# State-space sequence layer followed by a routed mixture-of-experts feed-forward

A Trainium2 kernel in raw Bass, and a series of changes to it. Each change is traced through the code, then its result is given.

The kernel handles 16 tiles of 128 tokens: a loop over tiles runs the state-space mixer, routes each token to 6 of 32 experts, and GpSimd scatters the token rows into per-expert lists in the DRAM tensor `lists`. A table built from the expert counts then gives each expert a first tile `base` and a tile count `n`. In the expert phase the sync engine loads row tiles into the four-slot `x_ring`, the tensor engine applies the expert's two weight matrices, the vector engine copies the result to the four-slot `y_ring`, and GpSimd stores it in `results` and reloads the two weight buffers `w_exp`. In the last phase GpSimd gathers six rows per token from `results`, the sync engine loads the residual plus the shared part from `h3_dram`, and the vector engine combines them for the output. Engines and DMAs are ordered by explicit semaphores with running counts, some seeded so that the first ring slots count as free.

## The inputs

The reference program's inputs, by name, type and shape:

~~~text
x: float32 [8, 256, 64, 2]
L0_tok_log_dt: float32 [256]
L0_tok_B_ri: float32 [256, 64, 2]
L0_tok_inv_A_real: float32 [256, 64]
L0_tok_A_imag: float32 [256, 64]
L0_attn_w_in: float32 [2048, 512]
L0_attn_w_param: float32 [2064, 512]
L0_attn_w_out: float32 [512, 1024]
L0_ffn_Wr: float32 [32, 512]
L0_ffn_br: float32 [32]
L0_ffn_W1: float32 [32, 256, 512]
L0_ffn_W2: float32 [32, 512, 256]
L0_ffn_Ws1: float32 [512, 512]
L0_ffn_Ws2: float32 [512, 512]
~~~

## The kernel

This version passes the check below. Parts that the changes do not touch are left out, as marked.

~~~python
import numpy as np
import concourse.bass as bass
from concourse import mybir
from contextlib import ExitStack
F32 = mybir.dt.float32
I32 = mybir.dt.int32
U32 = mybir.dt.uint32
ALU = mybir.AluOpType
ACT = mybir.ActivationFunctionType
AX = mybir.AxisListType
P = 128
NB, NH, D = 8, 256, 512
NT = NB * NH // P
J = 8
HEADS, DS, DH = 16, 64, 64
NCK = 16
KT = D // P
EXP, MH, TOPK, GROUPS, GTOP = 32, 256, 6, 8, 4
GSZ = EXP // GROUPS
SCALE = 2.5
EPS = 1e-5
CAP = NT * P + P
def wait_alone(engine, sem, value, counted):
    engine.wait_ge(sem, value)
    if not isinstance(value, int):
        engine.sem_inc(counted, 1)
class Steps:
    def __init__(self, engine, sem, per_tile=0, counted=None):
        self.engine, self.sem, self.per_tile, self.counted = engine, sem, per_tile, counted
        self.base, self.n = 0, 0
    def start(self, tile):
        self.base, self.n = tile * self.per_tile, 0
    def link(self, instruction, alone=False):
        self.n += 1
        instruction.then_inc(self.sem, 1)
        if alone:
            wait_alone(self.engine, self.sem, self.base + self.n, self.counted)
        else:
            self.engine.wait_ge(self.sem, self.base + self.n)
    def end(self):
        assert self.n == self.per_tile, (self.n, self.per_tile)
def build(nc, t):
    ctx = ExitStack()
    with ctx:
        def sb(name, shape, dt=F32):
            return ctx.enter_context(nc.sbuf_tensor(name, shape, dt))
        def sem(name):
            return ctx.enter_context(nc.semaphore(name))
# ... lines 49 to 115 left out
        bank = [ctx.enter_context(nc.psum_tensor(f"bank{i}", [P, 512], F32)) for i in range(8)]
        lists = nc.dram_tensor("expert_rows", [EXP * CAP, D], F32, kind="Internal").ap()
        results = nc.dram_tensor("expert_results", [NT * P * TOPK + P, D], F32, kind="Internal").ap()
        h3_dram = nc.dram_tensor("h_and_shared", [NT, P, D], F32, kind="Internal").ap()
# ... lines 120 to 123 left out
        s_out = sem("out_stored")
        s_h3 = sem("h3_stored")
        s_scat = sem("rows_scattered")
        k_const = sem("constants_ready")
        pool_step = sem("pool_prologue_step")
# ... lines 129 to 148 left out
        block = ctx.enter_context(nc.Block())
        waited_dve, waited_pool, waited_sp, waited_pe = (sem(n) for n in ("waited_dve", "waited_pool", "waited_sp", "waited_pe"))
        pre = bx[:, 0:5 * P].rearrange("p (k x) -> p k x", k=5)
        tmp = rd[:, :, :].rearrange("p (a b) i -> p a (b i)", a=16)
# ... lines 153 to 157 left out
        w_exp = [w_bx[:, par, :] for par in range(2)]
        w1 = [w_exp[par][:, 0:KT * MH].rearrange("p (k m) -> p k m", k=KT) for par in range(2)]
        w2 = [w_exp[par][:, KT * MH:].rearrange("p (k d) -> p k d", k=MH // P) for par in range(2)]
        x_ring, y_ring = w_bx[:, 2, :], w_bx[:, 3, :]
        xs, xsT, hu = xn[:, :], xT, us[:, 0:2, :]
        comb = [w_c[:, :, :].rearrange("p k n -> p (k n)"), w_r[:, :, :].rearrange("p k n -> p (k n)")]
        zeros_ready, zeros_in = sem("zeros_ready"), sem("zeros_stored")
        counts_done, tiles_ready, table_done, table_ready = (sem(n) for n in ("counts_done", "tiles_ready", "table_done", "table_ready"))
        tb_step = sem("table_step")
        w_first, w_in = sem("first_experts_loaded"), [sem(f"expert_weights_loaded{i}") for i in range(2)]
        x_in, xs_ready, trx_done, xsT_ready = (sem(n) for n in ("x_tile_loaded", "xs_ready", "xs_transposed", "xsT_ready"))
        h_done, relu_step, hu_ready = (sem(n) for n in ("h_done", "relu_step", "hu_ready"))
        y2_done, y_ready, y_out, y_free = (sem(n) for n in ("expert_y_done", "expert_y_ready", "expert_y_stored", "y_slots_freed"))
        gate_ready, pick_step = sem("gates_ready"), sem("pick_step")
        pick_ready, got_h3 = sem("picks_ready"), [sem(f"h3_loaded{i}") for i in range(2)]
# ... lines 173 to 175 left out
        RING = 4
        def expert_of(engine, e):
            return (engine.value_load(table[0:1, bass.ds(e, 1)], min_val=0, max_val=NT * TOPK + EXP),
                    engine.value_load(table[0:1, bass.ds(EXP + e, 1)], min_val=1, max_val=NT))
        def list_row(engine, e, i):
            return engine.value_load(table[0:1, bass.ds(2 * EXP + e * NT + i, 1)], min_val=0, max_val=EXP * CAP - P)
        def result_row(engine, e, i):
            return engine.value_load(table[0:1, bass.ds((2 + NT) * EXP + e * NT + i, 1)], min_val=0, max_val=NT * P * TOPK)
        def slot_of(tile):
            return bass.ds((tile % RING) * D, D)
        @block.sync
        def _(sp):
            sp.dma_start(pre, t["s4d"]).then_inc(s_pre, 16)
            sp.dma_start(c_in[:, :, :], t["c_tiles"][0]).then_inc(s_cin, 16)
            for dst, name in ((w_dt, "w_dt"), (w_bx, "w_bx"), (w_c, "w_c"), (w_r, "w_r")):
                sp.dma_start(dst[:, :, :], t[name]).then_inc(s_wf, 16)
            for dst, name in ((w_o, "w_o"), (w_rt, "w_rt"), (w_s1, "w_s1"), (w_s2, "w_s2")):
                sp.dma_start(dst[:, :, :], t[name]).then_inc(s_ws, 16)
            sp.dma_start(brow[:, :], t["br"]).then_inc(s_ws, 16)
            def load_c(g):
                wait_alone(sp, w_ready, g, waited_sp)
                sp.dma_start(c_in[:, :, :], tile_of(t["c_tiles"], g)).then_inc(s_cin, 16)
            def store_h3(g):
                wait_alone(sp, h3_ready, g + 1, waited_sp)
                sp.dma_start(tile_of(h3_dram, g), h2[:, :]).then_inc(s_h3, 16)
            sp.wait_ge(zeros_ready, 1)
            with sp.Fori(0, EXP) as e:
                sp.dma_start(lists.rearrange("(e r) d -> e r d", e=EXP)[bass.ds(e, 1), 0:P, :].rearrange("o r d -> (o r) d"),
                             x2T[:, :, :].rearrange("p k t -> p (k t)")).then_inc(zeros_in, 16)
            load_c(1)
            load_c(2)
            with sp.Fori(1, NT - 2) as g:
                load_c(g + 2)
                store_h3(g - 1)
            store_h3(NT - 3)
            store_h3(NT - 2)
            sp.wait_ge(res_done, 2 * NT)
            for par in range(2):
                sp.dma_start(w_exp[par], t["experts"][par]).then_inc(w_first, 16)
            store_h3(NT - 1)
            sp.wait_ge(table_ready, 1)
            sp.wait_ge(s_scat, 16 * TOPK * NT)
            sp.sem_inc(xs_ready, RING)
            sp.sem_inc(x_in, 16)
            def load_x(row, tile):
                wait_alone(sp, xs_ready, tile + 1, waited_sp)
                wait_alone(sp, x_in, 16 * (tile + 1), waited_sp)
                sp.dma_start(x_ring[:, slot_of(tile)], lists[bass.ds(row, P), :]).then_inc(x_in, 16)
            with sp.Fori(0, EXP) as e:
                base, n = expert_of(sp, e)
                with sp.Fori(0, n) as i:
                    load_x(list_row(sp, e, i), base + i)
            base, n = expert_of(sp, EXP - 1)
            load_x(0, sp.snap(base + n))
            sp.wait_ge(s_h3, 16 * NT)
            def load_h3(g, par):
                sp.dma_start(comb[par][:, 6 * D:7 * D], tile_of(h3_dram, g)).then_inc(got_h3[par], 16)
            def store_out(pair, par):
                wait_alone(sp, o_ready, 2 * pair + par + 1, waited_sp)
                for c in range(NB):
                    sp.dma_start(out_tiles[c][bass.ds((2 * pair + par) * 16, 16), :],
                                 comb[par][16 * c:16 * c + 16, 7 * D:8 * D]).then_inc(o_out[par], 16)
            for par in range(2):
                load_h3(par, par)
            with sp.Fori(0, NT // 2 - 1) as pair:
                for par in range(2):
                    store_out(pair, par)
                    load_h3(2 * pair + 2 + par, par)
            for par in range(2):
                store_out(NT // 2 - 1, par)
            for par in range(2):
                sp.wait_ge(o_out[par], 16 * NB * NT // 2)
        @block.gpsimd
        def _(pool):
            step = Steps(pool, pool_step)
            for m in (ident, m_gt, m_le, m_lt, ones):
                pool.memset(m[:, :], 0.0 if m is ident else 1.0)
            pool.memset(diag[:, :], 1.0)
            pool.memset(macc[:, :], 0.0)
            pool.iota(iota[:, :], pattern=[[1, EXP]], base=0, channel_multiplier=0,
                      allow_small_or_imprecise_dtypes=True)
            step.link(pool.memset(wd[:, :, :, :, :, :], 0.0))
            pool.affine_select(out=ident[:, :], in_=ident[:, :], compare_op=ALU.not_equal, fill=1.0,
                               base=0, pattern=[[-1, P]], channel_multiplier=1)
            pool.affine_select(out=m_gt[:, :], in_=m_gt[:, :], compare_op=ALU.is_gt, fill=0.0,
# ... lines 261 to 269 left out
            def front(g):
                fs = Steps(pool, fp_step, 7, waited_pool)
                fs.start(g)
                pool.wait_ge(s_cin, (g + 1) * 16)
                if not (isinstance(g, int) and g == 0):
                    wait_alone(pool, hgen_done, g, waited_pool)
                C = lambda i: c_in[:, i, :].rearrange("p (j c) -> p j c", j=J)
                Q = lambda i: q[:, i, bass.ds(g * J, J)].unsqueeze(2).broadcast_to([P, J, NB])
# ... lines 278 to 284 left out
                W = lambda i: w0[:, i, :, :].unsqueeze(3).broadcast_to([P, J, NB, 8])
                Z = lambda i: z64[:, i, bass.ds(g * J, J), :].unsqueeze(2).broadcast_to([P, J, NB, 8])
                T = lambda i: tp[:, i, :].rearrange("p (j c a) -> p j c a", j=J, c=NB)
                for i, (za, zb, op) in enumerate(((0, 1, ALU.subtract), (1, 0, ALU.add))):
                    pool.tensor_tensor(T(0), W(0), Z(za), ALU.mult)
                    fs.link(pool.tensor_tensor(T(1), W(1), Z(zb), ALU.mult))
                    for hh in range(2):
                        lanes = slice(64 * hh, 64 * hh + 64)
                        V = lambda k: tp[lanes, k, :].rearrange("p (j m par) -> p j par m", j=J, par=2)
# ... lines 294 to 299 left out
            def dt_tri(g):
                pool.wait_ge(dt_ready, g + 1)
                if not (isinstance(g, int) and g == 0):
                    pool.wait_ge(y_done, 2 * g)
                pool.tensor_tensor(rd[:, :, :], m_le[:, :].unsqueeze(1).broadcast_to([P, NCK, P]),
                                   dr[:, 3, :].unsqueeze(2).broadcast_to([P, NCK, P]), ALU.mult).then_inc(rd_ready, 1)
            def causal(g):
                for k in range(4):
                    wait_alone(pool, e_ready, 4 * g + k + 1, waited_pool)
                    part = rd[:, 4 * k:4 * k + 4, :]
                    pool.affine_select(out=part, in_=part, compare_op=ALU.is_ge, fill=0.0, base=0,
                                       pattern=[[0, 4], [1, P]], channel_multiplier=-1).then_inc(em_ready, 1)
            def scatter(g):
                wait_alone(pool, slot_ready, g + 1, waited_pool)
                for k in range(TOPK):
                    pool.indirect_dma_start(
                        out=lists, out_offset=bass.IndirectOffsetOnAxis(ap=slot_now[:, k:k + 1], axis=0),
                        in_=xn2[:, :], in_offset=None).then_inc(s_scat, 16)
                pool.wait_ge(s_scat, 16 * TOPK * (g + 1))
            pool.wait_ge(z_ready, 1)
            front(0)
            def iteration(g, first=False, last=False):
                if not last:
                    front(g + 1)
                dt_tri(g)
                causal(g)
                if not first:
                    scatter(g - 1)
            iteration(0, first=True)
            pool.wait_ge(zeros_in, 16 * EXP)
            with pool.Fori(1, NT - 1) as g:
                iteration(g)
            iteration(NT - 1, last=True)
            scatter(NT - 1)
            pool.wait_ge(table_ready, 1)
            pool.sem_inc(y_free, RING - 1)
            def store_y(e, i, tile):
                row = result_row(pool, e, i)
                pool.wait_ge(y_out, 16 * tile)
                pool.sem_inc(y_free, 1)
                wait_alone(pool, y_ready, tile + 2, waited_pool)
                pool.dma_start(results[bass.ds(row, P), :], y_ring[:, slot_of(tile)]).then_inc(y_out, 16)
            with pool.Fori(0, EXP // 2 - 1) as pair:
                for par in range(2):
                    e = 2 * pair + par
                    base, n = expert_of(pool, e)
                    with pool.Fori(0, n) as i:
                        store_y(e, i, base + i)
                    pool.dma_start(w_exp[par], t["experts"][bass.ds(e + 2, 1)].rearrange("o p n -> (o p) n")).then_inc(w_in[par], 16)
            for e in (EXP - 2, EXP - 1):
                base, n = expert_of(pool, e)
                with pool.Fori(0, n) as i:
                    store_y(e, i, base + i)
            wait_alone(pool, y_out, 16 * (base + n), waited_pool)
            def gather(pair, par):
                wait_alone(pool, pick_ready, 2 * pair + par + 1, waited_pool)
                for k in range(TOPK):
                    pool.indirect_dma_start(out=comb[par][:, D * k:D * k + D], out_offset=None, in_=results[0:NT * P * TOPK, :],
                                            in_offset=bass.IndirectOffsetOnAxis(ap=pick[:, par, k:k + 1], axis=0)).then_inc(got[par], 16)
            with pool.Fori(0, NT // 2) as pair:
                for par in range(2):
                    gather(pair, par)
        @block.scalar
        def _(act):
            nc.scalar.preload_act_table_set("natural_log_exp_and_others")
            act.wait_ge(s_pre, 16)
            act.activation(tmp[:, 0, :], pre[:, 0, :], ACT.Exp)
            act.activation(tmp[:, 1, :], pre[:, 2, :], ACT.Exp).then_inc(s_exps, 1)
            def front_h(g):
                act.wait_ge(hgen_done, g + 1)
                src = bank[6][:, :].rearrange("p (j hh c a) -> p j hh c a", j=J, hh=2, c=NB)
                for hh in range(2):
                    for a in range(KT):
                        last = act.activation(xT[:, a, :].rearrange("p (c hh j) -> p hh c j", hh=2, j=J)[:, hh],
                                              src[:, :, hh, :, a].rearrange("p j c -> p c j"), ACT.Copy)
                last.then_inc(hT_ready, 1)
            def front_x(g):
                act.wait_ge(xnT_done, g + 1)
                act.activation(xT[:, :, :], bank[6][:, :].rearrange("p (k t) -> p k t", k=KT), ACT.Copy).then_inc(xnT_ready, 1)
            def copy_bx(g, k):
                act.wait_ge(bx_done, 4 * g + k + 1)
                act.activation(bx_hd[:, :, 4 * k:4 * k + 4], bank[1 + k % 2][:, :].rearrange("p (h t) -> p t h", h=4),
                               ACT.Copy).then_inc(bx_copied, 1)
            def main(g, tail):
# ... lines 384 to 417 left out
            def tail_a(g):
                act.wait_ge(lsum_ready, g + 1)
                act.activation(s_rt[:, 1, :], s_rt[:, 0, :], ACT.Exp, scale=-1.0).then_inc(rexp2_ready, 1)
                act.wait_ge(up_done, g + 1)
                ts = Steps(act, ta_step, 1)
                ts.start(g)
                ts.link(act.activation(us[:, :, :], bank[3][:, :].rearrange("p (k t) -> p k t", k=KT), ACT.Relu))
                ts.end()
                act.activation(us[:, :, :], us[:, :, :], ACT.Square).then_inc(us_ready, 1)
            def copy_st(g):
                act.wait_ge(st_done, g + 1)
                act.activation(st[:, :, :], bank[0][0:DS, :].rearrange("p (c h) -> p c h", c=NB), ACT.Copy).then_inc(st_ready, 1)
            front_h(0)
            front_x(0)
            def iteration(g, first=False, last=False):
                main(g, not first)
                if not last:
                    front_h(g + 1)
                copy_st(g)
                if not last:
                    front_x(g + 1)
            iteration(0, first=True)
            act.wait_ge(zeros_in, 16 * EXP)
            with act.Fori(1, NT - 1) as g:
                iteration(g)
            iteration(NT - 1, last=True)
# ... lines 444 to 446 left out
            def copy_x(tile):
                act.wait_ge(trx_done, tile + 1)
                act.activation(xsT[:, :, :], bank[2][:, :].rearrange("p (k t) -> p k t", k=KT), ACT.Copy).then_inc(xsT_ready, 1)
            act.wait_ge(table_ready, 1)
            copy_x(0)
            with act.Fori(0, EXP) as e:
                base, n = expert_of(act, e)
                with act.Fori(0, n) as i:
                    tile = act.snap(base + i)
                    for m in range(2):
                        act.wait_ge(h_done, 2 * tile + m + 1)
                        act.activation(hu[:, m, :], bank[m][:, 0:P], ACT.Relu).then_inc(relu_step, 1)
                        act.wait_ge(relu_step, 2 * tile + m + 1)
                        act.activation(hu[:, m, :], hu[:, m, :], ACT.Square).then_inc(hu_ready, 1)
                    copy_x(tile + 1)
        @block.vector
        def _(dve):
            step = Steps(dve, dve_pre)
            L = step.link
# ... lines 466 to 468 left out
            T = lambda i: tmp[:, i, :]
# ... lines 470 to 497 left out
            def cmul(link, o, a, b, s, minus=False):
                tt(s[0], a[0], b[0], ALU.mult)
                tt(s[1], a[1], b[1], ALU.mult)
                tt(s[2], a[0], b[1], ALU.mult)
                link(tt(s[3], a[1], b[0], ALU.mult))
                tt(o[0], s[0], s[1], ALU.subtract)
                link(tt(o[1], s[2], s[3], ALU.add))
# ... lines 505 to 574 left out
            def front_ln(g):
                dve.wait_ge(htok_done, g + 1)
                dve.tensor_copy(h_new[:, :], bank[6][:, :]).then_inc(hnew_step, 1)
                dve.wait_ge(hnew_step, g + 1)
                layernorm(g, 0, h_new[:, :], xn[:, :], xn_ready)
            def dt_in(g):
                ms = Steps(dve, mv_step, 2)
                ms.start(g)
                dve.tensor_copy(h_cur[:, :], h_new[:, :])
                dve.wait_ge(dtraw_done, g + 1)
                sc = tv[:, 0:P].rearrange("p (k j) -> p k j", j=J)
                ms.link(tt(sc, bank[0][:, 0:P].rearrange("p (k j) -> p k j", j=J),
                           diag[:, :].unsqueeze(1).broadcast_to([P, NCK, J]), ALU.mult))
                ms.link(dve.tensor_reduce(dr[:, 0, :], sc, AX.X, ALU.add))
                stt(dr[:, 1, :], dr[:, 0, :], -1.0, dr[:, 0, :], ALU.mult, ALU.min).then_inc(dtin_ready, 1)
                ms.end()
            def dt_out(g):
                dve.wait_ge(sp_ready, g + 1)
                stt(dr[:, 3, :], dr[:, 0, :], 0.0, dr[:, 2, :], ALU.max, ALU.add).then_inc(dt_ready, 1)
            gstep = sem("silu_step")
            def silu(g):
                for b in range(2):
                    dve.wait_ge(rexp_ready, 2 * g + b + 1)
                    gs = Steps(dve, gstep, 4)
                    gs.base = g * 4 + 2 * b
                    part = gt[:, 4 * b:4 * b + 4, :]
                    gs.link(ts_(part, part, 1.0, None, ALU.add))
                    gs.link(dve.reciprocal(part, part))
                    tt(part, part, bank[1 + b][:, :].rearrange("p (q t) -> p q t", q=4), ALU.mult).then_inc(g_ready, 1)
# ... lines 604 to 620 left out
            def gate_y(g):
                for b in range(2):
                    dve.wait_ge(y_done, 2 * g + b + 1)
                    part = gt[:, :, 64 * b:64 * b + 64]
                    tt(part, part, bank[1 + b][:, :].rearrange("p (t q) -> p q t", q=8), ALU.mult).then_inc(yg_ready, 1)
            h2_step = sem("h2_step")
            def main_out(g, tail):
                dve.wait_ge(out_done, g + 1)
                if tail:
                    dve.wait_ge(s_h3, 16 * g)
                tt(h2[:, :], h_cur[:, :], bank[7][:, :], ALU.add).then_inc(h2_step, 1)
                dve.wait_ge(h2_step, g + 1)
                if tail:
                    dve.wait_ge(s_scat, 16 * TOPK * g)
                layernorm(g, 1, h2[:, :], xn2[:, :], xn2_ready)
            NS = 21
            def route(g):
                rs_ = Steps(dve, tv_step, NS, waited_dve)
                rs_.start(g)
                K = rs_.link
# ... lines 641 to 680 left out
            def place(g):
                rs_ = Steps(dve, rank_step, 3)
                rs_.start(g)
                dve.wait_ge(rank_done, g + 1)
                rs_.link(tt(oh[:, 1, :, :], oh[:, 0, :, :],
                            bank[7][:, 0:EXP].unsqueeze(1).broadcast_to([P, TOPK, EXP]), ALU.mult))
                rs_.link(dve.tensor_reduce(posf[:, 0:TOPK], oh[:, 1, :, :], AX.X, ALU.add))
                rs_.link(stt(slot_now[:, :], tixf[:, 1, 0:TOPK], float(CAP), posf[:, 0:TOPK], ALU.mult, ALU.add))
                rs_.end()
                dve.tensor_copy(chosen[:, bass.ds(g, 1), 0:TOPK].rearrange("p a k -> p (a k)"), tixf[:, 1, 0:TOPK])
                dve.tensor_copy(place_in[:, bass.ds(g, 1), 0:TOPK].rearrange("p a k -> p (a k)"), posf[:, 0:TOPK])
                tt(macc[:, :], macc[:, :], msk[:, :], ALU.add).then_inc(slot_ready, 1)
            def shared(g):
                dve.wait_ge(down_done, g + 1)
                tt(h2[:, :], h2[:, :], bank[3][:, :], ALU.add).then_inc(h3_ready, 1)
# ... lines 696 to 700 left out
            def iteration(g, first=False, last=False):
                dt_in(g)
                if not last:
                    v_gen(g + 1)
                dt_out(g)
                silu(g)
                if not first:
                    route(g - 1)
                chunks(g)
                if not first:
                    shared(g - 1)
                if not last:
                    front_ln(g + 1)
                if not first:
                    place(g - 1)
                gate_y(g)
                main_out(g, not first)
# ... lines 718 to 725 left out
            B = tb.link
# ... lines 727 to 748 left out
            def copy_x(tile):
                dve.wait_ge(x_in, 16 * (tile + 2))
                dve.wait_ge(trx_done, tile)
                dve.tensor_copy(xs, x_ring[:, slot_of(tile)]).then_inc(xs_ready, 1)
# ... lines 753 to 755 left out
            with dve.Fori(0, EXP) as e:
                base, n = expert_of(dve, e)
                with dve.Fori(0, n) as i:
                    tile = dve.snap(base + i)
                    copy_x(tile + 1)
                    dve.wait_ge(y_free, tile + 1)
                    dve.wait_ge(y2_done, tile + 1)
                    dve.tensor_copy(y_ring[:, slot_of(tile)], bank[3][:, :]).then_inc(y_ready, 1)
            def picks(g, par):
                ps = Steps(dve, pick_step, 3)
                ps.start(g)
                now = lambda kept: kept[:, bass.ds(g, 1), 0:TOPK].rearrange("p a k -> p (a k)")
                ps.link(tt(oh[:, 0, :, :], iota[:, :].unsqueeze(1).broadcast_to([P, TOPK, EXP]),
                           now(chosen).unsqueeze(2).broadcast_to([P, TOPK, EXP]), ALU.is_equal))
                ps.link(tt(oh[:, 1, :, :], oh[:, 0, :, :], behind[:, :].unsqueeze(1).broadcast_to([P, TOPK, EXP]), ALU.mult))
                ps.link(dve.tensor_reduce(posf[:, 0:TOPK], oh[:, 1, :, :], AX.X, ALU.add))
                ps.end()
                tt(pick[:, par, :], posf[:, 0:TOPK], now(place_in), ALU.add).then_inc(pick_ready, 1)
                dve.tensor_copy(gnow[:, par, :], gate[:, bass.ds(g, 1), 0:TOPK].rearrange("p a k -> p (a k)")).then_inc(gate_ready, 1)
            def combine(pair, par, last=False):
                g = 2 * pair + par
                cs = Steps(dve, comb_step, TOPK - 1)
                cs.start(g)
                dve.wait_ge(gate_ready, g + 1)
                dve.wait_ge(got_h3[par], 16 * (pair + 1))
                dve.wait_ge(got[par], 16 * TOPK * (pair + 1))
                wait_out(pair, par)
                o = comb[par][:, 7 * D:8 * D]
                for k in range(TOPK):
# ... lines 785 to 789 left out
                ins.then_inc(o_ready, 1)
                if not last:
                    dve.wait_ge(o_ready, g + 1)
                    picks(g + 2, par)
            def wait_out(pair, par):
                if isinstance(pair, int) and pair == 0:
                    return
                dve.wait_ge(o_out[par], 16 * NB * pair)
            for par in range(2):
                picks(par, par)
            for par in range(2):
                combine(0, par)
            with dve.Fori(1, NT // 2 - 1) as pair:
                for par in range(2):
                    combine(pair, par)
            for par in range(2):
                combine(NT // 2 - 1, par, last=True)
        @block.tensor
        def _(pe):
            def hgen(g):
                pe.wait_ge(v_ready, g + 1)
                pe.wait_ge(w_ready, g + 1)
                for j in range(J):
                    for par in range(2):
                        for i in range(2):
                            mm = pe.matmul(bank[6][64 * par:64 * par + 64, 64 * j:64 * j + 64], vz[:, i, j, :],
                                           wd[:, i, j, :, par, :], start=(i == 0), stop=(i == 1))
                mm.then_inc(hgen_done, 1)
            def four_transposes(dst, src, done):
                for k in range(KT):
                    mm = pe.transpose(dst[:, P * k:P * k + P], src(k), ident[:, :])
                mm.then_inc(done, 1)
            def tr_h(g):
                pe.wait_ge(hT_ready, g + 1)
                four_transposes(bank[6], lambda k: xT[:, k, :], htok_done)
            def tr_x(g):
                pe.wait_ge(xn_ready, g + 1)
                four_transposes(bank[6], lambda k: xn[:, P * k:P * k + P], xnT_done)
            def project(dst, w, cols, n, done):
                for m in range(n):
                    for k in range(KT):
                        mm = pe.matmul(dst[:, P * m:P * m + P], w[:, k, cols + P * m:cols + P * m + P], xT[:, k, :],
                                       start=(k == 0), stop=(k == KT - 1))
                mm.then_inc(done, 1)
            def projections(g, tail):
                pe.wait_ge(xnT_ready, g + 1)
                if not (isinstance(g, int) and g == 0):
                    pe.wait_ge(st_ready, g)
                project(bank[0], w_dt, 0, 1, dtraw_done)
                for k in range(4):
                    if k < 2:
                        if not (isinstance(g, int) and g == 0):
                            pe.wait_ge(yg_ready, 2 * g - 1 + k)
                    else:
# ... lines 844 to 853 left out
            def tr_x2(g):
                pe.wait_ge(xn2_ready, g + 1)
                if not (isinstance(g, int) and g == 0):
                    pe.wait_ge(h3_ready, g)
                four_transposes(bank[3], lambda k: xn2[:, P * k:P * k + P], x2T_done)
            def experts_in(g, dtin):
                pe.wait_ge(x2T_ready, g + 1)
                if dtin is not None:
                    pe.wait_ge(dtin_ready, dtin)
                for k in range(KT):
                    mm = pe.matmul(bank[0][:, 0:EXP], x2T[:, k, :], w_rt[:, k, :], start=(k == 0), stop=(k == KT - 1))
                mm.then_inc(logits_done, 1)
                for m in range(KT):
                    for k in range(KT):
                        mm = pe.matmul(bank[3][:, P * m:P * m + P], w_s1[:, k, P * m:P * m + P], x2T[:, k, :],
                                       start=(k == 0), stop=(k == KT - 1))
                mm.then_inc(up_done, 1)
            def decays(g, tail):
                pe.wait_ge(dt_ready, g + 1)
# ... lines 873 to 876 left out
                for b in range(2):
                    if not (isinstance(g, int) and g == 0):
                        pe.wait_ge(p_ready, 4 * g - 1 + b)
                    pe.matmul(bank[4 + b][0:DS, :], ones[:, 0:DS], rd_half[:, 4 * b:4 * b + 4, 1, :],
# ... lines 881 to 887 left out
            def scores(g):
                for k in range(4):
# ... lines 890 to 893 left out
                    for i in range(4):
                        mm = pe.transpose(bank[1 + k % 2][:, P * i:P * i + P], bx_ck[:, 4 * k + i, :], ident[:, :])
                    mm.then_inc(bxtr_done, 1)
                for k in range(4):
                    if k < 2:
# ... lines 899 to 901 left out
                    for i in range(4):
                        ck = 4 * k + i
                        mm = pe.matmul(bank[4 + k % 2][:, P * i:P * i + P], bx_ck[0:DS, ck, :], ct_ck[:, ck // 2, ck % 2, :],
                                       start=True, stop=True)
                    mm.then_inc(scores_done, 1)
            def experts_out(g):
                pe.wait_ge(us_ready, g + 1)
                for k in range(KT):
                    mm = pe.matmul(bank[3][:, :], us[:, k, :], w_s2[:, k, :], start=(k == 0), stop=(k == KT - 1))
                mm.then_inc(down_done, 1)
            def states(g):
                pe.wait_ge(xp_ready, 4 * g + 4)
                pe.wait_ge(decay_ready, g + 1)
                for c in range(NB):
                    mm = pe.matmul(bank[0][0:DS, DH * c:DH * c + DH], bd[:, c, :], xp[:, 2 * c, :], start=True, stop=True)
                mm.then_inc(st_done, 1)
            def outputs(g):
                pe.wait_ge(st_ready, g + 1)
# ... lines 920 to 922 left out
                for b in range(2):
                    pe.wait_ge(p_ready, 4 * g + 2 * b + 2)
                    for n in range(8):
                        ck = 8 * b + n
                        for par in range(2):
                            dst = bank[1 + b][64 * par:64 * par + 64, 64 * n:64 * n + 64]
                            mm = pe.matmul(dst, xp[:, ck, :], rd_par[:, ck, par], start=True, stop=(ck % 2 == 0))
                            if ck % 2:
                                mm = pe.matmul(dst, st[:, ck // 2, :], ct_par[:, ck, par], start=False, stop=True)
                    mm.then_inc(y_done, 1)
            def ranks(g):
                pe.wait_ge(mask_ready, g + 1)
                pe.matmul(bank[7][:, 0:EXP], m_lt[:, :], msk[:, :], start=True, stop=False)
                pe.matmul(bank[7][:, 0:EXP], ones[:, :], macc[:, :], start=False, stop=True).then_inc(rank_done, 1)
            def project_out(g, tail):
                pe.wait_ge(yg_ready, 2 * g + 2)
                if tail:
                    pe.wait_ge(slot_ready, g)
                for k in range(8):
                    mm = pe.matmul(bank[7][:, :], gt[:, k, :], w_o[:, k, :], start=(k == 0), stop=(k == 7))
                mm.then_inc(out_done, 1)
            pe.wait_ge(k_const, 1)
            hgen(0)
# ... lines 946 to 949 left out
            def iteration(g, first=False, last=False):
                projections(g, not first)
                if not first:
                    experts_in(g - 1, g + 1)
                decays(g, not first)
                if not last:
                    hgen(g + 1)
                scores(g)
                if not first:
                    experts_out(g - 1)
                if not last:
                    tr_h(g + 1)
                states(g)
                if not last:
                    tr_x(g + 1)
                if not first:
                    ranks(g - 1)
                outputs(g)
                project_out(g, not first)
            iteration(0, first=True)
            with pe.Fori(1, NT - 1) as g:
                iteration(g)
            iteration(NT - 1, last=True)
            tr_x2(NT - 1)
            pe.wait_ge(st_ready, NT)
            experts_in(NT - 1, None)
            ranks(NT - 1)
            experts_out(NT - 1)
            pe.wait_ge(slot_ready, NT)
            pe.matmul(bank[7][0:EXP, 0:P], macc[:, :], ones[:, :], start=True, stop=True).then_inc(counts_done, 1)
            pe.wait_ge(tiles_ready, 1)
            cnt, ntile = tv[0:EXP, 0:P], tv[0:EXP, P:P + EXP]
            pe.matmul(bank[6][:, 0:EXP], cnt, m_lt[0:EXP, 0:EXP], start=True, stop=True)
            for k, (a, b) in enumerate(((ntile, m_lt), (ntile, ident), (cnt[:, 0:EXP], ident))):
                mm = pe.matmul(bank[5][0:EXP, EXP * k:EXP * k + EXP], a, b[0:EXP, 0:EXP], start=True, stop=True)
            mm.then_inc(table_done, 1)
            def turn_x(tile):
                pe.wait_ge(xs_ready, tile + 1 + RING)
                four_transposes(bank[2], lambda k: xs[:, P * k:P * k + P], trx_done)
            pe.wait_ge(table_ready, 1)
            pe.sem_inc(y_ready, 1)
            turn_x(0)
            pe.wait_ge(w_first, 16 * 2)
            with pe.Fori(0, EXP // 2) as pair:
                for par in range(2):
                    base, n = expert_of(pe, 2 * pair + par)
                    wait_alone(pe, w_in[par], 16 * pair, waited_pe)
                    with pe.Fori(0, n) as i:
                        tile = pe.snap(base + i)
                        pe.wait_ge(xsT_ready, tile + 1)
                        for m in range(2):
                            for k in range(KT):
                                mm = pe.matmul(bank[m][:, 0:P], w1[par][:, k, P * m:P * m + P], xsT[:, k, :],
                                               start=(k == 0), stop=(k == KT - 1))
                            mm.then_inc(h_done, 1)
                        turn_x(tile + 1)
                        pe.wait_ge(y_ready, tile + 1)
                        for m in range(2):
                            pe.wait_ge(hu_ready, 2 * tile + m + 1)
                            mm = pe.matmul(bank[3][:, :], hu[:, m, :], w2[par][:, m, :], start=(m == 0), stop=(m == 1))
                        mm.then_inc(y2_done, 1)
def tile_of(tiles, g):
    if isinstance(g, int):
        return tiles[g]
    return tiles[bass.ds(g, 1)].rearrange("o a b c -> (o a) b c" if len(tiles.shape) == 4 else "o a b -> (o a) b")
_LAYOUTS = ("s4d", "c_tiles", "w_dt", "w_bx", "w_c", "w_r", "w_o", "w_rt", "w_s1", "w_s2", "br", "experts")
def layouts(x, log_dt, B_ri, inv_A_real, A_imag, w_in, w_param, w_out, Wr, br, W1, W2, Ws1, Ws2):
    def rows(a):
        return a.reshape(NT, 2, J, DS).transpose(1, 3, 0, 2).reshape(P, P)
    def contract(w):
        o, i = w.shape
        return np.ascontiguousarray(w.T.reshape(i // P, P, o).transpose(1, 0, 2))
    s4d = np.stack([rows(inv_A_real), rows(A_imag), rows(np.broadcast_to(log_dt[:, None], (NH, DS))),
                    rows(B_ri[..., 0]), rows(B_ri[..., 1])], axis=1)
    c = x.reshape(NB, NT, 2, J, DS, 2).transpose(1, 2, 4, 5, 3, 0).reshape(NT, P, 2, J * NB)
    wp = w_param.reshape(HEADS, 1 + 2 * DS, D)
    wi = w_in.reshape(2, HEADS, DH, D)
    w_bx = np.concatenate([wp[:, 1:1 + DS], wi[0]], axis=1).reshape(HEADS * P, D)
    d = {
        "s4d": s4d, "c_tiles": c, "w_bx": contract(w_bx), "w_c": contract(wp[:, 1 + DS:].reshape(HEADS * DS, D)),
        "w_r": contract(wi[1].reshape(HEADS * DH, D)),
        "w_dt": contract(np.broadcast_to(wp[None, :, 0], (J, HEADS, D)).reshape(P, D)),
        "w_o": contract(w_out), "w_rt": contract(Wr), "w_s1": contract(Ws1), "w_s2": contract(Ws2),
        "br": np.broadcast_to(br[None, :], (P, EXP)),
        "experts": np.stack([np.concatenate([contract(W1[e]).reshape(P, -1), contract(W2[e]).reshape(P, -1)], axis=1)
                             for e in range(EXP)]),
    }
    return {k: np.ascontiguousarray(v) for k, v in d.items()}
def kernel(x, L0_tok_log_dt, L0_tok_B_ri, L0_tok_inv_A_real, L0_tok_A_imag, L0_attn_w_in, L0_attn_w_param,
           L0_attn_w_out, L0_ffn_Wr, L0_ffn_br, L0_ffn_W1, L0_ffn_W2, L0_ffn_Ws1, L0_ffn_Ws2):
    import concourse.bacc as bacc
    from concourse.bass_utils import run_bass_kernel_spmd
    arrays = layouts(*(np.asarray(a) for a in (
# ... lines 1043 to 1045 left out
    t = {k: nc.dram_tensor(f"in_{k}", a.shape, F32, kind="ExternalInput").ap() for k, a in arrays.items()}
    t["out"] = nc.dram_tensor("out_0", (NB, NH, D), F32, kind="ExternalOutput").ap()
# ... lines 1048 to 1051 left out
~~~

## The check

Each version is built for the chip and then run in the instruction-level simulator with its race detector on. The run must end, and the outputs must be finite and agree with the reference within bounds. A version can fail by a data race (a PSUM bank conflict among them), a semaphore race, a deadlock, NaN or inf, wrong values, a read of memory that it has not written, or a refusal by the build. The simulator fills memory that was never written with NaN and refuses most reads of bytes that still belong to an earlier tile.

## Change 1, to the kernel above

~~~diff
--- before.py
+++ after.py
@@ -214,7 +214,6 @@
                 sp.dma_start(w_exp[par], t["experts"][par]).then_inc(w_first, 16)
             store_h3(NT - 1)
             sp.wait_ge(table_ready, 1)
-            sp.wait_ge(s_scat, 16 * TOPK * NT)
             sp.sem_inc(xs_ready, RING)
             sp.sem_inc(x_in, 16)
             def load_x(row, tile):
@@ -227,7 +226,6 @@
                     load_x(list_row(sp, e, i), base + i)
             base, n = expert_of(sp, EXP - 1)
             load_x(0, sp.snap(base + n))
-            sp.wait_ge(s_h3, 16 * NT)
             def load_h3(g, par):
                 sp.dma_start(comb[par][:, 6 * D:7 * D], tile_of(h3_dram, g)).then_inc(got_h3[par], 16)
             def store_out(pair, par):
@@ -332,13 +330,13 @@
             iteration(NT - 1, last=True)
             scatter(NT - 1)
             pool.wait_ge(table_ready, 1)
-            pool.sem_inc(y_free, RING - 1)
+            pool.sem_inc(y_free, RING)
             def store_y(e, i, tile):
                 row = result_row(pool, e, i)
-                pool.wait_ge(y_out, 16 * tile)
-                pool.sem_inc(y_free, 1)
                 wait_alone(pool, y_ready, tile + 2, waited_pool)
                 pool.dma_start(results[bass.ds(row, P), :], y_ring[:, slot_of(tile)]).then_inc(y_out, 16)
+                wait_alone(pool, y_out, 16 * (tile + 1), waited_pool)
+                pool.sem_inc(y_free, 1)
             with pool.Fori(0, EXP // 2 - 1) as pair:
                 for par in range(2):
                     e = 2 * pair + par
@@ -350,7 +348,6 @@
                 base, n = expert_of(pool, e)
                 with pool.Fori(0, n) as i:
                     store_y(e, i, base + i)
-            wait_alone(pool, y_out, 16 * (base + n), waited_pool)
             def gather(pair, par):
                 wait_alone(pool, pick_ready, 2 * pair + par + 1, waited_pool)
                 for k in range(TOPK):
@@ -990,24 +987,29 @@
             pe.sem_inc(y_ready, 1)
             turn_x(0)
             pe.wait_ge(w_first, 16 * 2)
-            with pe.Fori(0, EXP // 2) as pair:
+            def expert(pair, par):
+                base, n = expert_of(pe, 2 * pair + par)
+                if not isinstance(pair, int):
+                    wait_alone(pe, w_in[par], 16 * pair, waited_pe)
+                with pe.Fori(0, n) as i:
+                    tile = pe.snap(base + i)
+                    pe.wait_ge(xsT_ready, tile + 1)
+                    for m in range(2):
+                        for k in range(KT):
+                            mm = pe.matmul(bank[m][:, 0:P], w1[par][:, k, P * m:P * m + P], xsT[:, k, :],
+                                           start=(k == 0), stop=(k == KT - 1))
+                        mm.then_inc(h_done, 1)
+                    turn_x(tile + 1)
+                    pe.wait_ge(y_ready, tile + 1)
+                    for m in range(2):
+                        pe.wait_ge(hu_ready, 2 * tile + m + 1)
+                        mm = pe.matmul(bank[3][:, :], hu[:, m, :], w2[par][:, m, :], start=(m == 0), stop=(m == 1))
+                    mm.then_inc(y2_done, 1)
+            for par in range(2):
+                expert(0, par)
+            with pe.Fori(1, EXP // 2) as pair:
                 for par in range(2):
-                    base, n = expert_of(pe, 2 * pair + par)
-                    wait_alone(pe, w_in[par], 16 * pair, waited_pe)
-                    with pe.Fori(0, n) as i:
-                        tile = pe.snap(base + i)
-                        pe.wait_ge(xsT_ready, tile + 1)
-                        for m in range(2):
-                            for k in range(KT):
-                                mm = pe.matmul(bank[m][:, 0:P], w1[par][:, k, P * m:P * m + P], xsT[:, k, :],
-                                               start=(k == 0), stop=(k == KT - 1))
-                            mm.then_inc(h_done, 1)
-                        turn_x(tile + 1)
-                        pe.wait_ge(y_ready, tile + 1)
-                        for m in range(2):
-                            pe.wait_ge(hu_ready, 2 * tile + m + 1)
-                            mm = pe.matmul(bank[3][:, :], hu[:, m, :], w2[par][:, m, :], start=(m == 0), stop=(m == 1))
-                        mm.then_inc(y2_done, 1)
+                    expert(pair, par)
 def tile_of(tiles, g):
     if isinstance(g, int):
         return tiles[g]
~~~

The change drops the sync engine's waits on `s_scat` and `s_h3`, moves the `y_out` wait in `store_y` behind its own store with `y_free` raised afterwards, and unrolls the tensor engine's first expert pair. Two things are to be checked: whether every scatter into `lists` has landed before `load_x` reads it, and whether every `store_h3` write to `h3_dram` has landed before `load_h3` reads it.

`scatter(g)` issues six indirect DMAs into `lists`, 96 counts on `s_scat`, so sixteen tiles make 1536. The scatter of the last tile and `pe.wait_ge(slot_ready, NT)` are released by the same `slot_ready` count of 16, so the expert counts behind the table are formed from `macc` beside that scatter. The vector engine's `dve.wait_ge(s_scat, 16 * TOPK * g)` in `main_out` ends at 16 * 6 * 15 = 1440. After `table_ready`, SP itself raises `xs_ready` by 4 and `x_in` by 16, which is all that `load_x` for tile 0 waits for. That read of `lists` rests on 1440, with the last tile's six writes still free to be in flight on another queue. The Trainium skill's DMA page gives only a full completion count as order between DMAs, so this is a data race on `lists`.

`store_h3(NT - 1)` takes `s_h3` to 256, while `main_out` waits for at most 240. No printed wait on `s_h3` thus covers that store before `load_h3` of tile 15, which is reached only after all of `load_x`.

Verdict: it fails with a data race.

Result: the version failed with a data race.

~~~text
RaceCondition: Single-core race (core 0)
READ(expert_rows) without proper synchronization with prior op WRITE(expert_rows) that updates rows_scattered to 1456, but this READ only waited on rows_scattered >= 1440. Both are SDMA packets (numbered per (queue, engine) ring, over the whole run, in the order their producers registered them): prior is packet #90 on SWDGE queue 0 (qPoolDynamic) engine 0; current is packets on HWDGE queue of SP (qSPDynamicHW) engines 0,1,2,3,4,5,6,7,8,9,10,11,12,13,14,15 (#81 on engine 0): different DMA queues, and nothing but a waited semaphore orders packets across queues. Remedy: wait the earlier DMA's sem [cut]
[cut]
~~~

## Change 2, to the kernel above

~~~diff
--- before.py
+++ after.py
@@ -332,13 +332,13 @@
             iteration(NT - 1, last=True)
             scatter(NT - 1)
             pool.wait_ge(table_ready, 1)
-            pool.sem_inc(y_free, RING - 1)
+            pool.sem_inc(y_free, RING)
             def store_y(e, i, tile):
                 row = result_row(pool, e, i)
-                pool.wait_ge(y_out, 16 * tile)
-                pool.sem_inc(y_free, 1)
                 wait_alone(pool, y_ready, tile + 2, waited_pool)
                 pool.dma_start(results[bass.ds(row, P), :], y_ring[:, slot_of(tile)]).then_inc(y_out, 16)
+                wait_alone(pool, y_out, 16 * (tile + 1), waited_pool)
+                pool.sem_inc(y_free, 1)
             with pool.Fori(0, EXP // 2 - 1) as pair:
                 for par in range(2):
                     e = 2 * pair + par
@@ -350,7 +350,6 @@
                 base, n = expert_of(pool, e)
                 with pool.Fori(0, n) as i:
                     store_y(e, i, base + i)
-            wait_alone(pool, y_out, 16 * (base + n), waited_pool)
             def gather(pair, par):
                 wait_alone(pool, pick_ready, 2 * pair + par + 1, waited_pool)
                 for k in range(TOPK):
~~~

The change makes `store_y` wait for its own store on `y_out` before raising `y_free`, starts `y_free` at `RING`, and drops the `y_out` wait before the gathers. Two things are to be checked: whether `y_free` lets the vector engine overwrite a `y_ring` slot only after that slot's store has landed, and whether every store into `results` has landed before `gather` reads it.

`y_free` starts at `RING`, 4, and gains one after `wait_alone(pool, y_out, 16 * (tile + 1), waited_pool)`, so it reads 4 + t + 1 only once store t has landed. The vector engine writes slot `tile % RING` after `dve.wait_ge(y_free, tile + 1)`. Tiles 0 to 3 need 1 to 4, which the seed gives, and use each slot for the first time. Tile t from 4 on needs 4 + (t - 4) + 1, so store t - 4, the previous user of that slot, has landed. One store is outstanding at a time, so no later store's increments can fill the count. `y_ready` is seeded with 1 and reaches t + 2 after the copy of tile t, which releases store t; nothing waits in a circle.

Every trip of `store_y` now waits for its own store before it ends. The last trip has `tile` equal to `base + n - 1` and waits for 16 * (base + n), the count the dropped line asked for. `gather` follows in GpSimd's program, so its DMAs are issued after every write to `results` has landed.

Verdict: it passes the check.

Result: the version passed the check.

## Change 3, to the kernel above

~~~diff
--- before.py
+++ after.py
@@ -350,7 +350,6 @@
                 base, n = expert_of(pool, e)
                 with pool.Fori(0, n) as i:
                     store_y(e, i, base + i)
-            wait_alone(pool, y_out, 16 * (base + n), waited_pool)
             def gather(pair, par):
                 wait_alone(pool, pick_ready, 2 * pair + par + 1, waited_pool)
                 for k in range(TOPK):
~~~

The change removes the GpSimd wait on `y_out` for `16 * (base + n)` that stood between the last expert's stores and the gathers. Two things are to be checked: whether the waits inside `store_y` cover every store into `results` that a `gather` may read, the last one included, and whether `pick_ready` becomes high enough for the first `gather` only after those stores have landed.

In `store_y` the wait stands before the store: `pool.wait_ge(y_out, 16 * tile)` covers stores 0 to tile - 1, and the store of `tile` is issued afterwards. Let T be `base + n` of expert 31. The last trip has tile T - 1, waits for 16 * (T - 1), and issues a store that will add 16 more. The removed line was the wait for 16 * T, and GpSimd now goes straight to `gather`.

`pick_ready` is raised by `picks`, which works from `chosen`, `behind` and `place_in` after the vector engine's tile loop. The last tile of that loop waited for `y_free` to reach T. `y_free` starts at 3 and reaches T in trip T - 4 of `store_y`, after `y_out` of 16 * (T - 4), so `pick_ready` vouches for no later store. The first `gather` then reads `results` while the last store is unwaited. Both sit on GpSimd's DMA queue, but the Trainium skill's DMA page says that a later DMA there can read stale bytes without a semaphore wait. This is a data race on `results`.

Verdict: it fails with a data race.

Result: the version failed with a data race.

~~~text
RaceCondition: Single-core race (core 0)
READ(expert_results) without proper synchronization with prior op WRITE(expert_results) that updates expert_y_stored to 1728, but this READ only waited on expert_y_stored >= 1712. Both are SDMA packets (numbered per (queue, engine) ring, over the whole run, in the order their producers registered them): prior is packets on SWDGE queue 0 (qPoolDynamic) engines 0,1,2,3,4,5,6,7,8,9,10,11,12,13,14,15 (#233 on engine 0); current is packet #237 on SWDGE queue 0 (qPoolDynamic) engine 9: one is a single packet on engine 9 and the other is sprayed over several engines, of which that one is not known to [cut]
[cut]
~~~
